# A change to a kernel

A Trainium2 kernel in raw Bass. Each change is traced through the code before it is run; then its result is given, and at the end why.

## The inputs

From the reference program:

~~~python
kernel_name = 'mk_adaln_d2_jaxref_r8_9b3cc8'
~~~

The reference program's inputs, by name, type and shape:

~~~text
L0_attn_x: float32 [4, 1024, 128]
L0_attn_Wq: float32 [128, 128]
L0_attn_Wk: float32 [128, 128]
L0_attn_Wv: float32 [256, 128]
L0_attn_Wg: float32 [256, 128]
L0_attn_Wo: float32 [128, 256]
L0_attn_gnorm_w: float32 [64]
L0_ffn_Wm: float32 [128, 128]
L0_ffn_bm: float32 [128]
L0_ffn_expert_emb: float32 [16, 16]
L0_ffn_W1: float32 [16, 16, 64]
L0_ffn_b1: float32 [16, 64]
L0_ffn_W2: float32 [16, 64, 16]
L0_ffn_b2: float32 [16, 16]
L0_ffn_Wo: float32 [128, 128]
L0_ffn_bo: float32 [128]
L0_c: float32 [4, 128]
L0_wmod: float32 [128, 768]
L1_attn_Q: float32 [64, 128, 16]
L1_attn_K: float32 [64, 128, 16]
L1_attn_V: float32 [64, 128, 16]
L1_attn_W: float32 [128, 64, 16]
L1_ffn_w_gate: float32 [352, 128]
L1_ffn_w_up: float32 [352, 128]
L1_ffn_w_down: float32 [128, 352]
L1_c: float32 [4, 128]
L1_wmod: float32 [128, 768]
~~~

## The kernel

This version passes the check below. Parts that the changes do not touch are left out, as marked.

~~~python
from contextlib import ExitStack
import concourse.bass as bass
from concourse import mybir
F32 = mybir.dt.float32
BF16 = mybir.dt.bfloat16
U32 = mybir.dt.uint32
ALU = mybir.AluOpType
ACT = mybir.ActivationFunctionType
AX_X = mybir.AxisListType.X
ds = bass.ds
B, T, D = 4, 1024, 128
P = 128
TB = T // P
NT = B * TB
GT = 4
GW = GT * P
NG = TB // GT
EPS = 1e-5
RH, RK, RV = 4, 32, 64
RVW = RH * RV
GH, HD, NE, NI = 8, 16, 16, 64
EP = NE // 2
HW = NE * HD // 2
X_PART = (0, 0, 1, 1, 0, 2)
W_PART = (0, 1, 0, 1, 2, 0)
KX = len(X_PART) * HD
KST = KX + 3
AH, AD = 16, 64
AP = AH // 2
FI = 352
FC = (128, 128, 96)
QB = 16
ROUND = 0.5 * 1.5 * 2.0 ** 23
BELOW_HALF = 1.0 - 2.0 ** -23
BIG = 1e30
ONE = 1
def columns(*items):
    at, where = 0, {}
    for name, width in items:
        where[name] = (at, width)
        at += width
    return where, at
CONSTS, CW = columns(("ident", P), ("chunk_decay", 1), ("gnorm", 1), ("causal", P), ("rank", NE), ("pick", 2 * 32),
                     ("b2", 2), ("bm", 1))
R_CONSTS, RCW = columns(("cos", T), ("sin", T), ("decay_mask", RH * P), ("q_decay", P), ("k_decay", P),
                        ("head_block", RVW))
def freed(base, k, ring):
    return base + max(k - ring + 1, 0)
def block_model_kernel(nc, io, out, stop=4):
    ctx = ExitStack()
    with ctx:
        def sem(name):
            return ctx.enter_context(nc.semaphore(name))
        def sems(prefix, names):
            return {n: sem(prefix + n) for n in names.split()}
        def sb(name, shape, dt=F32):
            return ctx.enter_context(nc.sbuf_tensor(name, shape, dt))
        banks = ctx.enter_context(nc.psum_tensor("banks", [P, 8, 512], F32))
# ... lines 59 to 68 left out
        eps = sb("eps", [P, TB])
        eps_sum = sb("eps_sum", [P, RH])
        ARENA = 43500
        arena = sb("arena", [P, ARENA])
        class Carver:
            def __init__(self, at=0):
                self.at = at
            def __call__(self, *dims, dt=F32):
# ... lines 77 to 89 left out
        def cst(name):
            at, width = CONSTS[name]
            return const[:, at:at + width]
        ident = cst("ident")
        ident16 = sb("ident16", [P, P], BF16)
        causal16 = sb("causal16", [P, P], BF16)
        carve = Carver()
        xn = carve(NG, GT, D)
        hT = carve(NG, GW)
        PHASE = carve.at
# ... lines 100 to 104 left out
        OVER = carve.at
# ... lines 106 to 138 left out
        carve3 = Carver(PHASE)
        w_qkv = carve3(3, D)
        w_z = carve3(AP, D)
        q_pair = carve3(T)
        k_pair = carve3(T)
        v_pair = carve3(TB, 2 * AD)
        probs = carve3(4, T)
        probsT = carve3(4, T)
        yT = carve3(AP, T)
        neg_max = carve3(2 * TB)
        denom = carve3(2 * TB)
        inv_den = carve3(2 * TB)
        carve4 = Carver(PHASE)
        FW = GT * FI
# ... lines 153 to 189 left out
        delta = carve(2, D)
        assert carve.at <= W1_AT, carve.at
        def rcst(name):
            at, width = R_CONSTS[name]
            return r_const[:, at:at + width]
        parts_dram = nc.dram_tensor("parts_dram", (2 * B, P, 3, GW), BF16).ap()
        wT_dram = nc.dram_tensor("wT_dram", (2 * B, P, GW), F32).ap()
        delta_g = sb("delta_g", [P, GT, D])
        loaded = sems("loaded_", "const mod x retention experts")
        setup = sems("setup_", "pool tanh twice silu wide mm evac cols abs sign rows wo")
# ... lines 200 to 210 left out
        a = sems("a_", "xn xnT hT w wz q k v q_sb k_sb v_sb s max exp inv norm pT even odd pv y z delta x bn mv")
# ... lines 212 to 217 left out
            def __init__(self, eng, chain_sem):
                self.eng, self.sem, self.base, self.k = eng, chain_sem, 0, 0
            def at(self, base):
                self.base, self.k = base, 0
            def link(self, ins):
                ins.then_inc(self.sem, 1)
                self.k += 1
                self.eng.wait_ge(self.sem, self.base + self.k)
        def bank(n):
            return banks[:, n, :]
        def apart(eng):
            eng.sem_inc(kept_apart, 1)
        def rstd_of_batch(pool, phase, b):
            n = phase * B + b
            cols = ds(b * TB, TB)
            pool.wait_ge(stats_ready, n + 1)
            apart(pool)
            pool.tensor_tensor(rstd[:, cols], meanvar[:, cols, 1], eps[:, :], ALU.add).then_inc(var_ready, 1)
            pool.wait_ge(var_ready, n + 1)
            apart(pool)
            pool.tensor_tensor(rstd[:, cols], rstd[:, cols], minus_half[:, :], ALU.pow).then_inc(rstd_ready, 1)
        def norm_group(dve, phase, sg, b, g):
            if g == 0:
                dve.wait_ge(rstd_ready, phase * B + b + 1)
            dve.wait_ge(sg["xnT"], ONE + freed(NG * b, g, NG))
            for k in range(GT):
                tile = b * TB + g * GT + k
                dve.tensor_scalar(xn[:, g, k, :], x[:, ds(tile, 1), :], meanvar[:, ds(tile, 1), 0],
                                  rstd[:, ds(tile, 1)], ALU.subtract, ALU.mult).then_inc(sg["xn"], 1)
        def transpose_group(pe, sg, b, g, to):
            for k in range(GT):
                pe.wait_ge(sg["xn"], ONE + TB * b + GT * g + k + 1)
                last = pe.transpose(bank(to)[:, k * P:(k + 1) * P], xn[:, g, k, :], ident)
            last.then_inc(sg["xnT"], 1)
        def modulate_group(act, sg, b, g, layer, shift, scale, frm):
            act.wait_ge(sg["xnT"], ONE + NG * b + g + 1)
            apart(act)
            act.activation(hT[:, g, :], bank(frm), ACT.Identity, scale=mod_cols[:, layer, scale, ds(b, 1)],
                           bias=mod_cols[:, layer, shift, ds(b, 1)]).then_inc(sg["hT"], 1)
        def keep_stats(dve, sg, b):
            dve.wait_ge(sg["mv"], ONE + TB * b + TB)
            apart(dve)
            dve.tensor_copy(meanvar[:, ds(TB * b, TB), :], tile_meanvar[:, :, :]).then_inc(stats_ready, 1)
        def update_tile(dve, sg, n, tile, gated, t):
            dve.wait_ge(sg["delta"], ONE + n + 1)
            dve.tensor_tensor(x[:, ds(tile, 1), :], x[:, ds(tile, 1), :], gated, ALU.add).then_inc(sg["x"], 1)
            dve.wait_ge(sg["x"], ONE + n + 1)
            apart(dve)
            dve.bn_stats(tile_stats[:, t, :], x[:, ds(tile, 1), :]).then_inc(sg["bn"], 1)
            dve.wait_ge(sg["bn"], ONE + n + 1)
            apart(dve)
            dve.bn_aggr(tile_meanvar[:, t, :], tile_stats[:, t, :]).then_inc(sg["mv"], 1)
        ROUTE_STEPS = 14
        def split(dve, to, rest, frm, done, base):
            chain = Chain(dve, done)
            chain.at(ONE + base)
            chain.link(dve.tensor_copy(to[:, 0, :], frm))
            chain.link(dve.tensor_tensor(rest, frm, to[:, 0, :], ALU.subtract))
            chain.link(dve.tensor_copy(to[:, 1, :], rest))
            chain.link(dve.tensor_tensor(to[:, 2, :], rest, to[:, 1, :], ALU.subtract))
        def route_group(dve, chain, b, g):
            def by(a):
                return a.rearrange("p (n e) -> p n e", e=NE)
            n = GT * GH
            R = {k: by(v[:, g, :]) for k, v in route.items()}
            m = {k: v[:, g, :] for k, v in small.items()}
            W = {k: v.unsqueeze(2).broadcast_to([P, n, NE]) for k, v in m.items()}
# ... lines 285 to 306 left out
        QUANT_STEPS = 9
        def quantise(dve, chain, to, frm, width):
            def by(v):
                return v.rearrange("p (n q) -> p n q", q=QB)
            def small(v):
                return v[:, 0:width // QB]
            def wide(v):
                return v[:, 0:width // QB].unsqueeze(2).broadcast_to([P, width // QB, QB])
# ... lines 315 to 324 left out
        def update_group(dve, sg, frm, n, b, g, layer, row, last=False):
            group = ds(TB * b + GT * g, GT)
            gates = mod_rows[:, ds(layer * B + b, 1), row, :].broadcast_to([P, GT, D])
            dve.tensor_tensor(delta_g[:, :, :], frm.rearrange("p (k d) -> p k d", k=GT), gates, ALU.mult).then_inc(sg["delta"], 1)
            dve.wait_ge(sg["delta"], ONE + n + 1)
            dve.tensor_tensor(x[:, group, :], x[:, group, :], delta_g[:, :, :], ALU.add).then_inc(sg["x"], 1)
            dve.wait_ge(sg["x"], ONE + n + 1)
            apart(dve)
            if last:
                return
            for k in range(GT):
                dve.bn_stats(tile_stats[:, GT * g + k, :], x[:, ds(TB * b + GT * g + k, 1), :]).then_inc(sg["bn"], 1)
            dve.wait_ge(sg["bn"], ONE + GT * n + GT)
            apart(dve)
            for k in range(GT):
                dve.bn_aggr(tile_meanvar[:, GT * g + k, :], tile_stats[:, GT * g + k, :]).then_inc(sg["mv"], 1)
            if g == NG - 1:
                keep_stats(dve, sg, b)
        PIECES_BEFORE = [sum(2 * (1 + k // GT) for k in range(i)) for i in range(TB + 1)]
        PIECES = PIECES_BEFORE[TB]
        def take_turned(eng, n, i, hh):
            done = a[("even", "odd")[hh]]
            for half in range(1 + i // GT):
                w = min(GW, (i + 1) * P - half * GW)
                eng.wait_ge(a["pT"], ONE + PIECES * n + PIECES_BEFORE[i] + 2 * half + hh + 1)
                if half == 0:
                    eng.wait_ge(a["pv"], ONE + freed(TB * n, i, 2))
                to = probsT[:, 2 * (i % 2) + hh, half * GW:half * GW + w]
                if hh == 0:
                    eng.tensor_copy(to, bank(4)[:, 0:w]).then_inc(done, 1)
                else:
                    eng.activation(to, bank(5)[:, 0:w], ACT.Copy).then_inc(done, 1)
        @block.sync
        def _(sp):
            sp.dma_start(const[:, :], io["const"]).then_inc(loaded["const"], 16)
            sp.dma_start(r_const, io["r_const"]).then_inc(loaded["const"], 16)
            sp.dma_start(cT, io["cT"]).then_inc(loaded["mod"], 16)
            sp.dma_start(wmod[:, 0, :], io["wmod0"]).then_inc(loaded["mod"], 16)
            sp.dma_start(wmod[:, 1, :], io["wmod1"]).then_inc(loaded["mod"], 16)
            for b in range(B):
                sp.dma_start(x[:, b * TB:(b + 1) * TB, :],
# ... lines 366 to 395 left out
                def widen(c2, c):
                    by_expert = wT_dram[ds(c, 1)].rearrange("o (n e) t -> e (o n) t", e=NE // 2)
                    for x8 in range(NE // 2):
                        sp.dma_start(w_wide[x8 * HD:(x8 + 1) * HD, c2, :, :],
                                     by_expert[x8:x8 + 1].broadcast_to([HD, 2 * GH, GW])).then_inc(e[f"wide{c2}"], 16)
# ... lines 401 to 409 left out
            if stop >= 3:
                sp.wait_ge(e["x"], ONE + NG * B)
                sp.dma_start(w_z, io["wz"]).then_inc(a["wz"], 16)
                with sp.Fori(0, B) as b:
                    with sp.Fori(0, AP) as p:
                        sp.wait_ge(a["v"], ONE + AP * b + p)
                        sp.dma_start(w_qkv, io["qkv"][ds(p, 1)].rearrange("o c n d -> (o c) n d")).then_inc(a["w"], 16)
            if stop >= 4:
                sp.wait_ge(f["zero"], ONE + 1)
                for n, name in enumerate(("w_gate", "w_up")):
                    full = 2 * P
                    sp.dma_start(w_raw[:, 3 * P * n:3 * P * n + full].rearrange("p (c k) -> p c k", c=2),
                                 io[name][0:full, :].rearrange("(c p) k -> p c k", p=P)).then_inc(f["w"], 16)
                    sp.dma_start(w_raw[0:FI - full, 3 * P * n + full:3 * P * (n + 1)], io[name][full:FI, :]).then_inc(f["w"], 16)
                sp.dma_start(w_raw[:, 6 * P:6 * P + FI], io["w_down"]).then_inc(f["w"], 16)
# ... lines 425 to 442 left out
        def _(pool):
# ... lines 444 to 446 left out
            pool.memset(eps[:, :], EPS).then_inc(setup["pool"], 1)
            pool.memset(eps_sum[:, :], EPS * RV).then_inc(setup["pool"], 1)
            pool.wait_ge(setup["pool"], 3)
# ... lines 450 to 488 left out
            if stop >= 3:
                with pool.Fori(0, B) as b:
                    rstd_of_batch(pool, 2, b)
                    with pool.Fori(0, AP) as p:
                        for i in range(TB):
                            for hh in range(2):
                                u = 2 * i + hh
                                n = (i + 1) * P
                                pool.wait_ge(a["inv"], ONE + 2 * TB * (AP * b + p) + u + 1)
                                row = probs[:, 2 * (i % 2) + hh, 0:n]
                                pool.tensor_tensor(row, row, inv_den[:, u:u + 1].broadcast_to([P, n]), ALU.mult).then_inc(a["norm"], 1)
            if stop >= 4:
                pool.wait_ge(a["x"], ONE + NG * B)
                pool.memset(w_raw, 0.0).then_inc(f["zero"], 1)
# ... lines 503 to 505 left out
        def _(act):
# ... lines 507 to 551 left out
            if stop >= 2:
# ... lines 553 to 569 left out
                with act.Fori(0, NG * B) as c:
# ... lines 571 to 577 left out
                    act.wait_ge(e["out"], ONE + c)
                    act.activation(combT, bank(6), ACT.Copy).then_inc(e["combT"], 1)
            if stop >= 3:
                with act.Fori(0, B) as b:
                    for g in range(NG):
                        modulate_group(act, a, b, g, 1, 0, 1, g)
                    with act.Fori(0, AP) as p:
                        n = AP * b + p
                        act.wait_ge(a["q"], ONE + n + 1)
                        act.activation(q_pair, banks[:, 0:2, :].rearrange("p n t -> p (n t)"), ACT.Copy, scale=1.0 / (2 * AD)).then_inc(a["q_sb"], 1)
                        act.wait_ge(a["v"], ONE + n + 1)
                        act.activation(v_pair.rearrange("p t v -> p (t v)"), banks[:, 4:6, :].rearrange("p n t -> p (n t)"), ACT.Copy).then_inc(a["v_sb"], 1)
                        for step in range(TB + 2):
                            if step < TB:
                                for hh in range(2):
                                    u = 2 * step + hh
                                    slot = 2 * (step % 2) + hh
                                    w = (step + 1) * P
                                    act.wait_ge(a["max"], ONE + 2 * TB * n + u + 1)
                                    act.wait_ge(a["pT"], ONE + PIECES * n + PIECES_BEFORE[max(step - 1, 0)])
                                    act.activation(probs[:, slot, 0:w], banks[:, 2 * hh:2 * hh + 2, :].rearrange("p n t -> p (n t)")[:, 0:w],
                                                   ACT.Exp, bias=neg_max[:, u:u + 1], accum_out=denom[:, u:u + 1]).then_inc(a["exp"], 1)
                            if 1 <= step <= TB:
                                take_turned(act, n, step - 1, 1)
                            if step in (GT + 1, TB + 1):
                                half = step // TB
                                act.wait_ge(a["pv"], ONE + TB * n + GT * half + GT)
                                if half == 0:
                                    act.wait_ge(a["z"], ONE + 2 * b)
                                apart(act)
                                act.activation(yT[:, ds(p, 1), half * GW:(half + 1) * GW].rearrange("p o t -> p (o t)"), bank(6 + half), ACT.Copy).then_inc(a["y"], 1)
            if stop >= 4:
                for n, (to, width) in enumerate(((gateT, 3 * P), (upT, 3 * P))):
                    act.wait_ge(f["wT"], ONE + n + 1)
                    act.activation(to, bank(n)[:, 0:width], ACT.Copy).then_inc(f["wT_sb"], 1)
                act.wait_ge(f["wT"], ONE + 3)
                act.activation(downT[:, 0:2, :], bank(2)[:, 0:2 * P].rearrange("p (c n) -> p c n", c=2), ACT.Copy).then_inc(f["wT_sb"], 1)
# ... lines 615 to 633 left out
        def _(pe):
# ... lines 635 to 743 left out
                def hidden_unit(cj, u):
                    pe.wait_ge(e["gelu"], ONE + 4 * cj + u + 1)
                    for n in range(2):
                        pair = 2 * u + n
                        last = pe.matmul(bank(2 * (u % 2) + n), w1_stack[0:KST, pair * P:(pair + 1) * P],
                                         stack_flat[0:KST, ds(cj, 1), :].rearrange("k o t -> k (o t)"), start=True, stop=True)
                    last.then_inc(e["hid"], 1)
                def outputs(cj, half):
                    pe.wait_ge(e["gelu"], ONE + 2 + 4 * cj + 2 * half + 2)
                    pe.wait_ge(e["z"], ONE + 2 * cj + half + 1)
                    for n in range(4):
                        last = pe.matmul(bank(4 + half)[32 * n:32 * n + 32, :], w2_pairs[:, 4 * half + n, :],
                                         hidden[:, 2 * half + n // 2, n % 2 * GW:(n % 2 + 1) * GW], start=True, stop=True)
                    last.then_inc(e["mm2"], 1)
                def head_group(cj, last=False):
                    for half in range(2):
                        if not (last and half):
                            for u in range(2):
                                hidden_unit(cj + half, (2 * (1 - half)) + u)
                        outputs(cj, half)
# ... lines 764 to 783 left out
                def chunk(c, c2, last=False):
                    with pe.Fori(0, GH - last) as j:
                        head_group(GH * c + j)
                    if last:
                        head_group(GH * c + GH - 1, last=True)
                    combine(c, c2)
# ... lines 790 to 794 left out
            if stop >= 3:
                pe.wait_ge(e["delta"], ONE + NG * B)
                pe.wait_ge(mask16, 2)
                with pe.Fori(0, B) as b:
                    for g in range(NG):
                        pe.wait_ge(a["delta"], ONE + NG * b)
                        transpose_group(pe, a, b, g, g)
                    with pe.Fori(0, AP) as p:
                        n = AP * b + p
                        pe.wait_ge(a["hT"], ONE + NG * b + NG)
                        pe.wait_ge(a["w"], ONE + 16 * n + 16)
                        pe.wait_ge(a["exp"], ONE + 2 * TB * n)
                        for m, done in enumerate(("q", "k")):
                            for g in range(NG):
                                last = pe.matmul(bank(2 * m + g), w_qkv[:, m, :], hT[:, g, :], start=True, stop=True)
                            last.then_inc(a[done], 1)
                        pe.wait_ge(a["even"], ONE + PIECES // 2 * n)
                        pe.wait_ge(a["odd"], ONE + PIECES // 2 * n)
                        for t in range(TB):
                            last = pe.matmul(bank(4 + t // GT)[:, t % GT * P:(t % GT + 1) * P], hT[:, t // GT, t % GT * P:(t % GT + 1) * P],
                                             w_qkv[:, 2, :], start=True, stop=True)
                        last.then_inc(a["v"], 1)
                        pe.wait_ge(a["q_sb"], ONE + n + 1)
                        pe.wait_ge(a["k_sb"], ONE + n + 1)
                        for step in range(TB + 2):
                            if step < TB:
                                i = step
                                for hh in range(2):
                                    head = slice(hh * AD, (hh + 1) * AD)
                                    if i:
                                        pe.wait_ge(a["exp"], ONE + 2 * TB * n + 2 * (i - 1) + hh + 1)
                                    for at in range(0, (i + 1) * P, GW):
                                        w = min(GW, (i + 1) * P - at)
                                        pe.matmul(bank(2 * hh + at // GW)[:, 0:w], q_pair[head, i * P:(i + 1) * P], k_pair[head, at:at + w],
                                                  start=True, stop=False, skip_group_check=True)
                                    diag = i * P % GW
                                    pe.matmul(bank(2 * hh + i // GT)[:, diag:diag + P], ident16[:, :], causal16[:, :], start=False, stop=True,
                                              skip_group_check=True).then_inc(a["s"], 1)
                            if 2 <= step:
                                i = step - 2
                                if i == 0:
                                    pe.wait_ge(a["v_sb"], ONE + n + 1)
                                if i % GT == 0:
                                    pe.wait_ge(a["y"], ONE + 2 * n)
                                pe.wait_ge(a["even"], ONE + PIECES // 2 * n + PIECES_BEFORE[i + 1] // 2)
                                pe.wait_ge(a["odd"], ONE + PIECES // 2 * n + PIECES_BEFORE[i + 1] // 2)
                                for kk in range(i + 1):
                                    for hh in range(2):
                                        last = pe.matmul(bank(6 + i // GT)[hh * AD:(hh + 1) * AD, i % GT * P:(i % GT + 1) * P],
                                                         v_pair[:, kk, hh * AD:(hh + 1) * AD], probsT[:, 2 * (i % 2) + hh, kk * P:(kk + 1) * P],
                                                         start=(kk == 0), stop=(kk == i), skip_group_check=True)
                                last.then_inc(a["pv"], 1)
                            if 1 <= step <= TB:
                                i = step - 1
                                for half in range(1 + i // GT):
                                    for hh in range(2):
                                        if half == 0:
                                            pe.wait_ge(a["norm"], ONE + 2 * TB * n + 2 * i + hh + 1)
                                        pe.wait_ge(a[("even", "odd")[hh]], ONE + PIECES // 2 * n + PIECES_BEFORE[i] // 2 + half)
                                        if i == 0:
                                            pe.wait_ge(a["v_sb"], ONE + n + 1)
                                        for kk in range(GT * half, min(GT * half + GT, i + 1)):
                                            last = pe.transpose(bank(4 + hh)[:, kk % GT * P:(kk % GT + 1) * P],
                                                                probs[:, 2 * (i % 2) + hh, kk * P:(kk + 1) * P], ident)
                                        last.then_inc(a["pT"], 1)
                    pe.wait_ge(a["wz"], ONE + 16)
                    pe.wait_ge(a["y"], ONE + 2 * AP * b + 2 * AP)
                    pe.wait_ge(a["exp"], ONE + 2 * TB * AP * b + 2 * TB * AP)
                    for t in range(TB):
                        for p in range(AP):
# ... lines 865 to 912 left out
        def _(dve):
# ... lines 914 to 1000 left out
                        dve.tensor_tensor(delta[:, t % 2, :], bank(0)[:, 0:D], mod_rows[:, ds(b, 1), 0, :].rearrange("p o d -> p (o d)"), ALU.mult).then_inc(r["delta"], 1)
# ... lines 1002 to 1031 left out
            if stop >= 3:
                dve.tensor_copy(ident16[:, :], ident).then_inc(mask16, 1)
                dve.tensor_copy(causal16[:, :], cst("causal")).then_inc(mask16, 1)
                with dve.Fori(0, B) as b:
                    for g in range(NG):
                        norm_group(dve, 2, a, b, g)
                    with dve.Fori(0, AP) as p:
                        n = AP * b + p
                        dve.wait_ge(a["k"], ONE + n + 1)
                        dve.tensor_copy(k_pair, banks[:, 2:4, :].rearrange("p n t -> p (n t)")).then_inc(a["k_sb"], 1)
                        for step in range(TB + 1):
                            if step < TB:
                                for hh in range(2):
                                    u = 2 * step + hh
                                    dve.wait_ge(a["s"], ONE + 2 * TB * n + u + 1)
                                    dve.wait_ge(a["exp"], ONE + 2 * TB * n)
                                    dve.tensor_reduce(neg_max[:, u:u + 1], banks[:, 2 * hh:2 * hh + 2, :].rearrange("p n t -> p (n t)")[:, 0:(step + 1) * P],
                                                      AX_X, ALU.max, negate=True).then_inc(a["max"], 1)
                            if step >= 1:
                                take_turned(dve, n, step - 1, 0)
                            if step < TB:
                                for hh in range(2):
                                    u = 2 * step + hh
                                    dve.wait_ge(a["exp"], ONE + 2 * TB * n + u + 1)
                                    dve.wait_ge(a["norm"], ONE + 2 * TB * n)
                                    dve.reciprocal(inv_den[:, u:u + 1], denom[:, u:u + 1]).then_inc(a["inv"], 1)
# ... lines 1058 to 1073 left out
                                              rstd[:, ds(tile, 1)], ALU.subtract, ALU.mult).then_inc(f["xn"], 1)
# ... lines 1075 to 1097 left out
def kernel(**inputs):
# ... lines 1099 to 1101 left out
    def f(name):
        return np.asarray(inputs[name])
    const, r_const = np.zeros((P, CW), np.float32), np.zeros((P, RCW), np.float32)
    def put(name, a):
        to, (at, width) = (const, CONSTS[name]) if name in CONSTS else (r_const, R_CONSTS[name])
        to[:a.shape[0], at:at + width] = a
    inv = (np.float32(1.0) / np.float32(10000.0) ** (np.arange(0, RK, 2, dtype=np.float32) / np.float32(RK))).astype(np.float32)
# ... lines 1109 to 1111 left out
    put("cos", np.tile(cos, (2 * RH, 1)))
    put("sin", np.tile(np.concatenate([-sin, sin]), (RH, 1)))
# ... lines 1114 to 1124 left out
    put("rank", np.tile(NE - np.arange(NE), (P, 1)))
# ... lines 1126 to 1131 left out
    def swapped(w):
        return w.reshape(RH, 2, RK // 2, D)[:, ::-1].reshape(RH * RK, D)
# ... lines 1134 to 1166 left out
    io = {}
    for name in arrays:
        a = np.ascontiguousarray(arrays[name])
        arrays[name] = a
        io[name] = nc.dram_tensor(f"in_{name}", a.shape, mybir.dt.from_np(a.dtype), kind="ExternalInput").ap()
    out = nc.dram_tensor("out_0", (B, T, D), F32, kind="ExternalOutput").ap()
# ... lines 1173 to 1176 left out
~~~

## The check

Each version is built for the chip and then run in the instruction-level simulator with its race detector on. The run must end, and the outputs must be finite and agree with the reference within bounds. A version can fail by a data race, a semaphore race, a deadlock, NaN or inf, wrong values, a read of memory that it has not written, or a refusal by the build. The simulator fills memory that was never written with NaN and refuses most reads of bytes that still belong to an earlier tile. The race detector takes semaphore waits and drains, with what follows from them, as order. Queue order serves between TensorE's matmuls and transposes, except in the row-tile case below; on another engine it does not order a compute instruction's write after an earlier compute instruction's read, whatever the distance. It also counts as data races, when nothing orders them, two engines on one PSUM bank and 32-partition quadrant, reads included; two matmuls from different row tiles of one tiling mode into one bank and quadrant; and two Pool instructions in which different Q7 cores both read or both write the same 16 partitions, the cores being counted from each operand's start partition. A wait on an engine's compute instruction covers its earlier compute instructions. Most reads of SBUF or PSUM bytes last written under another tensor's name are refused, padding included.

## Change 1, to the kernel above

~~~diff
--- before.py
+++ after.py
@@ -66,6 +66,7 @@
         meanvar = sb("meanvar", [P, NT, 2])
         rstd = sb("rstd", [P, NT])
         minus_half = sb("minus_half", [P, TB])
+        minus_one = sb("minus_one", [P, 1])
         eps = sb("eps", [P, TB])
         eps_sum = sb("eps_sum", [P, RH])
         ARENA = 43500
@@ -137,11 +138,11 @@
         g_abs = carve(2 * B, D)
         g_sign = carve(2 * B, D)
         carve3 = Carver(PHASE)
-        w_qkv = carve3(3, D)
+        w_qkv = carve3(2, 3, D)
         w_z = carve3(AP, D)
-        q_pair = carve3(T)
-        k_pair = carve3(T)
-        v_pair = carve3(TB, 2 * AD)
+        q_pair = carve3(2, T)
+        k_pair = carve3(2, T)
+        v_pair = carve3(2, TB, 2 * AD)
         probs = carve3(4, T)
         probsT = carve3(4, T)
         yT = carve3(AP, T)
@@ -208,7 +209,7 @@
         e = sems("e_", "xn xnT hT wm t logits l0 exp parts parts_out0 parts_out1 wT_out0 wT_out1 spread w wT wT_sbuf step ones "
                        "hid gelu mm2 z comb combT out delta x bn mv w1_parts w1_rows wide0 wide1")
         e_route = sem("e_route")
-        a = sems("a_", "xn xnT hT w wz q k v q_sb k_sb v_sb s max exp inv norm pT even odd pv y z delta x bn mv")
+        a = sems("a_", "xn xnT hT w0 w1 wz proj q_sb k_sb v_sb s max exp inv norm pT even odd pv y z delta x bn mv")
         f = sems("f_", "zero w xn rows rows_q rows_qT wq wT wT_sb x_sb up tanh gated hidden hidden_q hT h_sb out delta x")
         mask16 = sem("mask16")
         f_step = sem("f_step")
@@ -342,18 +343,35 @@
                 keep_stats(dve, sg, b)
         PIECES_BEFORE = [sum(2 * (1 + k // GT) for k in range(i)) for i in range(TB + 1)]
         PIECES = PIECES_BEFORE[TB]
-        def take_turned(eng, n, i, hh):
+        def take_turned(eng, n, i, hh, prev):
             done = a[("even", "odd")[hh]]
             for half in range(1 + i // GT):
                 w = min(GW, (i + 1) * P - half * GW)
                 eng.wait_ge(a["pT"], ONE + PIECES * n + PIECES_BEFORE[i] + 2 * half + hh + 1)
                 if half == 0:
-                    eng.wait_ge(a["pv"], ONE + freed(TB * n, i, 2))
+                    eng.wait_ge(a["pv"], ONE + TB * n + i - 1 + (i == 0 and not prev))
                 to = probsT[:, 2 * (i % 2) + hh, half * GW:half * GW + w]
                 if hh == 0:
                     eng.tensor_copy(to, bank(4)[:, 0:w]).then_inc(done, 1)
                 else:
                     eng.activation(to, bank(5)[:, 0:w], ACT.Copy).then_inc(done, 1)
+        PROJECTIONS = (("q", 0), ("k", 0), ("q", 1), ("k", 1), ("v", 0), ("v", 1))
+        TAKEN_BY_SCALAR = (0, 2, 4)
+        def take_projection(eng, n, parity, m, frm):
+            name, g = PROJECTIONS[m]
+            eng.wait_ge(a["proj"], ONE + len(PROJECTIONS) * n + m + 1)
+            to = {"q": q_pair[:, parity, g * GW:(g + 1) * GW], "k": k_pair[:, parity, g * GW:(g + 1) * GW],
+                  "v": v_pair[:, parity, g * GT:(g + 1) * GT, :].rearrange("p t v -> p (t v)")}[name]
+            if m in TAKEN_BY_SCALAR:
+                eng.activation(to, bank(frm), ACT.Copy, scale=1.0 / (2 * AD) if name == "q" else 1.0).then_inc(a[name + "_sb"], 1)
+            else:
+                eng.tensor_copy(to, bank(frm)).then_inc(a[name + "_sb"], 1)
+        def pairs_of_batch(eng, b, pair):
+            pair(AP * b, 0, 0, False, 0)
+            with eng.Fori(0, AP // 2 - 1) as i:
+                pair(AP * b + 2 * i + 1, 2 * i + 1, 1, True, i + 1)
+                pair(AP * b + 2 * i + 2, 2 * i + 2, 0, True, i + 1)
+            pair(AP * b + AP - 1, AP - 1, 1, True, None)
         @block.sync
         def _(sp):
             sp.dma_start(const[:, :], io["const"]).then_inc(loaded["const"], 16)
@@ -410,10 +428,20 @@
             if stop >= 3:
                 sp.wait_ge(e["x"], ONE + NG * B)
                 sp.dma_start(w_z, io["wz"]).then_inc(a["wz"], 16)
+                def load_pair(p, parity):
+                    sp.dma_start(w_qkv[:, parity, :, :], io["qkv"][ds(p, 1)].rearrange("o c n d -> (o c) n d")).then_inc(a[f"w{parity}"], 16)
+                for parity in range(2):
+                    load_pair(parity, parity)
                 with sp.Fori(0, B) as b:
-                    with sp.Fori(0, AP) as p:
-                        sp.wait_ge(a["v"], ONE + AP * b + p)
-                        sp.dma_start(w_qkv, io["qkv"][ds(p, 1)].rearrange("o c n d -> (o c) n d")).then_inc(a["w"], 16)
+                    with sp.Fori(0, AP // 2 - 1) as i:
+                        for parity in range(2):
+                            sp.wait_ge(a["proj"], ONE + len(PROJECTIONS) * (AP * b + 2 * i + parity + 1))
+                            load_pair(2 * i + parity + 2, parity)
+                    for parity in range(2):
+                        sp.wait_ge(a["proj"], ONE + len(PROJECTIONS) * (AP * b + AP - 2 + parity + 1))
+                        load_pair(parity, parity)
+                for parity in range(2):
+                    sp.wait_ge(a[f"w{parity}"], ONE + 16 * (AP // 2 * B + 1))
             if stop >= 4:
                 sp.wait_ge(f["zero"], ONE + 1)
                 for n, name in enumerate(("w_gate", "w_up")):
@@ -444,9 +472,10 @@
             for c in counters:
                 pool.sem_inc(c, ONE)
             pool.memset(minus_half[:, :], -0.5).then_inc(setup["pool"], 1)
+            pool.memset(minus_one[:, :], -1.0).then_inc(setup["pool"], 1)
             pool.memset(eps[:, :], EPS).then_inc(setup["pool"], 1)
             pool.memset(eps_sum[:, :], EPS * RV).then_inc(setup["pool"], 1)
-            pool.wait_ge(setup["pool"], 3)
+            pool.wait_ge(setup["pool"], 4)
             pool.wait_ge(loaded["const"], 32)
             pool.memset(q_block, 0.0).then_inc(r["qzero"], 1)
             with pool.Fori(0, B) as b:
@@ -494,8 +523,10 @@
                             for hh in range(2):
                                 u = 2 * i + hh
                                 n = (i + 1) * P
+                                pool.wait_ge(a["exp"], ONE + 2 * TB * (AP * b + p) + u + 1)
+                                row = probs[:, 2 * (i % 2) + hh, 0:n]
+                                pool.tensor_tensor(inv_den[:, u:u + 1], denom[:, u:u + 1], minus_one[:, :], ALU.pow).then_inc(a["inv"], 1)
                                 pool.wait_ge(a["inv"], ONE + 2 * TB * (AP * b + p) + u + 1)
-                                row = probs[:, 2 * (i % 2) + hh, 0:n]
                                 pool.tensor_tensor(row, row, inv_den[:, u:u + 1].broadcast_to([P, n]), ALU.mult).then_inc(a["norm"], 1)
             if stop >= 4:
                 pool.wait_ge(a["x"], ONE + NG * B)
@@ -581,31 +612,40 @@
                 with act.Fori(0, B) as b:
                     for g in range(NG):
                         modulate_group(act, a, b, g, 1, 0, 1, g)
-                    with act.Fori(0, AP) as p:
-                        n = AP * b + p
-                        act.wait_ge(a["q"], ONE + n + 1)
-                        act.activation(q_pair, banks[:, 0:2, :].rearrange("p n t -> p (n t)"), ACT.Copy, scale=1.0 / (2 * AD)).then_inc(a["q_sb"], 1)
-                        act.wait_ge(a["v"], ONE + n + 1)
-                        act.activation(v_pair.rearrange("p t v -> p (t v)"), banks[:, 4:6, :].rearrange("p n t -> p (n t)"), ACT.Copy).then_inc(a["v_sb"], 1)
-                        for step in range(TB + 2):
-                            if step < TB:
-                                for hh in range(2):
-                                    u = 2 * step + hh
-                                    slot = 2 * (step % 2) + hh
-                                    w = (step + 1) * P
-                                    act.wait_ge(a["max"], ONE + 2 * TB * n + u + 1)
-                                    act.wait_ge(a["pT"], ONE + PIECES * n + PIECES_BEFORE[max(step - 1, 0)])
-                                    act.activation(probs[:, slot, 0:w], banks[:, 2 * hh:2 * hh + 2, :].rearrange("p n t -> p (n t)")[:, 0:w],
-                                                   ACT.Exp, bias=neg_max[:, u:u + 1], accum_out=denom[:, u:u + 1]).then_inc(a["exp"], 1)
-                            if 1 <= step <= TB:
-                                take_turned(act, n, step - 1, 1)
-                            if step in (GT + 1, TB + 1):
-                                half = step // TB
-                                act.wait_ge(a["pv"], ONE + TB * n + GT * half + GT)
-                                if half == 0:
-                                    act.wait_ge(a["z"], ONE + 2 * b)
-                                apart(act)
-                                act.activation(yT[:, ds(p, 1), half * GW:(half + 1) * GW].rearrange("p o t -> p (o t)"), bank(6 + half), ACT.Copy).then_inc(a["y"], 1)
+                    def take_y(n, p, half):
+                        act.wait_ge(a["pv"], ONE + TB * n + GT * half + GT)
+                        apart(act)
+                        act.activation(yT[:, ds(p, 1), half * GW:(half + 1) * GW].rearrange("p o t -> p (o t)"), bank(6 + half),
+                                       ACT.Copy).then_inc(a["y"], 1)
+                    def pair(n, p, parity, prev, next_turn):
+                        for step in range(TB):
+                            for hh in range(2):
+                                u = 2 * step + hh
+                                w = (step + 1) * P
+                                act.wait_ge(a["max"], ONE + 2 * TB * n + u + 1)
+                                turned = PIECES_BEFORE[step - 1] if step else (PIECES_BEFORE[TB - 1] - PIECES if prev else 0)
+                                act.wait_ge(a["pT"], ONE + PIECES * n + turned)
+                                act.activation(probs[:, 2 * (step % 2) + hh, 0:w], banks[:, 2 * hh:2 * hh + 2, :].rearrange("p n t -> p (n t)")[:, 0:w],
+                                               ACT.Exp, bias=neg_max[:, u:u + 1], accum_out=denom[:, u:u + 1]).then_inc(a["exp"], 1)
+                            if next_turn is not None and step == TB - 2:
+                                take_projection(act, n + 1, 1 - parity, 0, 6)
+                            if step:
+                                take_turned(act, n, step - 1, 1, prev)
+                            elif prev:
+                                take_turned(act, n - 1, TB - 1, 1, True)
+                            if prev and step == 1:
+                                take_y(n - 1, p - 1, 1)
+                            if step == GT + 1:
+                                take_y(n, p, 0)
+                            if next_turn is not None and step >= TB - 2:
+                                take_projection(act, n + 1, 1 - parity, 2 * (step - TB + 3), 6)
+                        if next_turn is None:
+                            take_turned(act, n, TB - 1, 1, True)
+                            take_y(n, p, 1)
+                    act.wait_ge(a["z"], ONE + 2 * b)
+                    for m in TAKEN_BY_SCALAR:
+                        take_projection(act, AP * b, 0, m, 2 + m)
+                    pairs_of_batch(act, b, pair)
             if stop >= 4:
                 for n, (to, width) in enumerate(((gateT, 3 * P), (upT, 3 * P))):
                     act.wait_ge(f["wT"], ONE + n + 1)
@@ -799,64 +839,91 @@
                     for g in range(NG):
                         pe.wait_ge(a["delta"], ONE + NG * b)
                         transpose_group(pe, a, b, g, g)
-                    with pe.Fori(0, AP) as p:
-                        n = AP * b + p
-                        pe.wait_ge(a["hT"], ONE + NG * b + NG)
-                        pe.wait_ge(a["w"], ONE + 16 * n + 16)
-                        pe.wait_ge(a["exp"], ONE + 2 * TB * n)
-                        for m, done in enumerate(("q", "k")):
-                            for g in range(NG):
-                                last = pe.matmul(bank(2 * m + g), w_qkv[:, m, :], hT[:, g, :], start=True, stop=True)
-                            last.then_inc(a[done], 1)
-                        pe.wait_ge(a["even"], ONE + PIECES // 2 * n)
-                        pe.wait_ge(a["odd"], ONE + PIECES // 2 * n)
-                        for t in range(TB):
-                            last = pe.matmul(bank(4 + t // GT)[:, t % GT * P:(t % GT + 1) * P], hT[:, t // GT, t % GT * P:(t % GT + 1) * P],
-                                             w_qkv[:, 2, :], start=True, stop=True)
-                        last.then_inc(a["v"], 1)
-                        pe.wait_ge(a["q_sb"], ONE + n + 1)
-                        pe.wait_ge(a["k_sb"], ONE + n + 1)
-                        for step in range(TB + 2):
-                            if step < TB:
-                                i = step
-                                for hh in range(2):
-                                    head = slice(hh * AD, (hh + 1) * AD)
-                                    if i:
-                                        pe.wait_ge(a["exp"], ONE + 2 * TB * n + 2 * (i - 1) + hh + 1)
-                                    for at in range(0, (i + 1) * P, GW):
-                                        w = min(GW, (i + 1) * P - at)
-                                        pe.matmul(bank(2 * hh + at // GW)[:, 0:w], q_pair[head, i * P:(i + 1) * P], k_pair[head, at:at + w],
-                                                  start=True, stop=False, skip_group_check=True)
-                                    diag = i * P % GW
-                                    pe.matmul(bank(2 * hh + i // GT)[:, diag:diag + P], ident16[:, :], causal16[:, :], start=False, stop=True,
-                                              skip_group_check=True).then_inc(a["s"], 1)
-                            if 2 <= step:
-                                i = step - 2
-                                if i == 0:
-                                    pe.wait_ge(a["v_sb"], ONE + n + 1)
-                                if i % GT == 0:
-                                    pe.wait_ge(a["y"], ONE + 2 * n)
-                                pe.wait_ge(a["even"], ONE + PIECES // 2 * n + PIECES_BEFORE[i + 1] // 2)
-                                pe.wait_ge(a["odd"], ONE + PIECES // 2 * n + PIECES_BEFORE[i + 1] // 2)
-                                for kk in range(i + 1):
-                                    for hh in range(2):
-                                        last = pe.matmul(bank(6 + i // GT)[hh * AD:(hh + 1) * AD, i % GT * P:(i % GT + 1) * P],
-                                                         v_pair[:, kk, hh * AD:(hh + 1) * AD], probsT[:, 2 * (i % 2) + hh, kk * P:(kk + 1) * P],
-                                                         start=(kk == 0), stop=(kk == i), skip_group_check=True)
-                                last.then_inc(a["pv"], 1)
-                            if 1 <= step <= TB:
-                                i = step - 1
-                                for half in range(1 + i // GT):
-                                    for hh in range(2):
-                                        if half == 0:
-                                            pe.wait_ge(a["norm"], ONE + 2 * TB * n + 2 * i + hh + 1)
-                                        pe.wait_ge(a[("even", "odd")[hh]], ONE + PIECES // 2 * n + PIECES_BEFORE[i] // 2 + half)
-                                        if i == 0:
-                                            pe.wait_ge(a["v_sb"], ONE + n + 1)
-                                        for kk in range(GT * half, min(GT * half + GT, i + 1)):
-                                            last = pe.transpose(bank(4 + hh)[:, kk % GT * P:(kk % GT + 1) * P],
-                                                                probs[:, 2 * (i % 2) + hh, kk * P:(kk + 1) * P], ident)
-                                        last.then_inc(a["pT"], 1)
+                    def project(n, turn, parity, m, to):
+                        name, g = PROJECTIONS[m]
+                        if m == 0:
+                            pe.wait_ge(a[f"w{parity}"], ONE + 16 * turn + 16)
+                        which = "qkv".index(name)
+                        if name != "v":
+                            last = pe.matmul(bank(to), w_qkv[:, parity, which, :], hT[:, g, :], start=True, stop=True)
+                        else:
+                            for k in range(GT):
+                                last = pe.matmul(bank(to)[:, k * P:(k + 1) * P], hT[:, g, k * P:(k + 1) * P], w_qkv[:, parity, which, :],
+                                                 start=True, stop=True)
+                        last.then_inc(a["proj"], 1)
+                    def project_next(n, turn, parity, m):
+                        if m == 0:
+                            pe.wait_ge(a["y"], ONE + 2 * (n - 1) + 1)
+                        else:
+                            name, g = PROJECTIONS[m - 1]
+                            pe.wait_ge(a[name + "_sb"], ONE + 2 * n + g + 1)
+                        project(n, turn, parity, m, 6)
+                    def scores_of(n, parity, i, prev):
+                        if i % GT == 0:
+                            pe.wait_ge(a["q_sb"], ONE + 2 * n + i // GT + 1)
+                            pe.wait_ge(a["k_sb"], ONE + 2 * n + i // GT + 1)
+                        for hh in range(2):
+                            head = slice(hh * AD, (hh + 1) * AD)
+                            if i or prev:
+                                pe.wait_ge(a["exp"], ONE + 2 * TB * n + 2 * (i - 1) + hh + 1)
+                            for at in range(0, (i + 1) * P, GW):
+                                w = min(GW, (i + 1) * P - at)
+                                pe.matmul(bank(2 * hh + at // GW)[:, 0:w], q_pair[head, parity, i * P:(i + 1) * P], k_pair[head, parity, at:at + w],
+                                          start=True, stop=False, skip_group_check=True)
+                            diag = i * P % GW
+                            pe.matmul(bank(2 * hh + i // GT)[:, diag:diag + P], ident16[:, :], causal16[:, :], start=False, stop=True,
+                                      skip_group_check=True).then_inc(a["s"], 1)
+                    def values_of(n, parity, i):
+                        if i == 0:
+                            pe.wait_ge(a["v_sb"], ONE + 2 * n + 2)
+                        if i == GT:
+                            pe.wait_ge(a["y"], ONE + 2 * n)
+                        pe.wait_ge(a["even"], ONE + PIECES // 2 * n + PIECES_BEFORE[i + 1] // 2)
+                        pe.wait_ge(a["odd"], ONE + PIECES // 2 * n + PIECES_BEFORE[i + 1] // 2)
+                        for kk in range(i + 1):
+                            for hh in range(2):
+                                last = pe.matmul(bank(6 + i // GT)[hh * AD:(hh + 1) * AD, i % GT * P:(i % GT + 1) * P],
+                                                 v_pair[:, parity, kk, hh * AD:(hh + 1) * AD], probsT[:, 2 * (i % 2) + hh, kk * P:(kk + 1) * P],
+                                                 start=(kk == 0), stop=(kk == i), skip_group_check=True)
+                        last.then_inc(a["pv"], 1)
+                    def turn_probs(n, i):
+                        for half in range(1 + i // GT):
+                            for hh in range(2):
+                                if half == 0:
+                                    pe.wait_ge(a["norm"], ONE + 2 * TB * n + 2 * i + hh + 1)
+                                pe.wait_ge(a[("even", "odd")[hh]], ONE + PIECES // 2 * n + PIECES_BEFORE[i] // 2 + half)
+                                for kk in range(GT * half, min(GT * half + GT, i + 1)):
+                                    last = pe.transpose(bank(4 + hh)[:, kk % GT * P:(kk % GT + 1) * P],
+                                                        probs[:, 2 * (i % 2) + hh, kk * P:(kk + 1) * P], ident)
+                                last.then_inc(a["pT"], 1)
+                    def pair(n, p, parity, prev, next_turn):
+                        for step in range(TB):
+                            def next_piece(slot):
+                                if next_turn is not None and step >= TB - 2:
+                                    project_next(n + 1, AP // 2 * b + next_turn, 1 - parity, 3 * (step - TB + 2) + slot)
+                            scores_of(n, parity, step, prev)
+                            next_piece(0)
+                            if step >= 2:
+                                values_of(n, parity, step - 2)
+                            elif prev:
+                                values_of(n - 1, 1 - parity, TB - 2 + step)
+                            next_piece(1)
+                            if step >= 1:
+                                if step == 1 and not prev:
+                                    pe.wait_ge(a["q_sb"], ONE + 2 * n + 2)
+                                    pe.wait_ge(a["k_sb"], ONE + 2 * n + 2)
+                                turn_probs(n, step - 1)
+                            elif prev:
+                                turn_probs(n - 1, TB - 1)
+                            next_piece(2)
+                        if next_turn is None:
+                            values_of(n, parity, TB - 2)
+                            turn_probs(n, TB - 1)
+                            values_of(n, parity, TB - 1)
+                    pe.wait_ge(a["hT"], ONE + NG * b + NG)
+                    for m in range(len(PROJECTIONS)):
+                        project(AP * b, AP // 2 * b, 0, m, 2 + m)
+                    pairs_of_batch(pe, b, pair)
                     pe.wait_ge(a["wz"], ONE + 16)
                     pe.wait_ge(a["y"], ONE + 2 * AP * b + 2 * AP)
                     pe.wait_ge(a["exp"], ONE + 2 * TB * AP * b + 2 * TB * AP)
@@ -1035,26 +1102,27 @@
                 with dve.Fori(0, B) as b:
                     for g in range(NG):
                         norm_group(dve, 2, a, b, g)
-                    with dve.Fori(0, AP) as p:
-                        n = AP * b + p
-                        dve.wait_ge(a["k"], ONE + n + 1)
-                        dve.tensor_copy(k_pair, banks[:, 2:4, :].rearrange("p n t -> p (n t)")).then_inc(a["k_sb"], 1)
-                        for step in range(TB + 1):
-                            if step < TB:
-                                for hh in range(2):
-                                    u = 2 * step + hh
-                                    dve.wait_ge(a["s"], ONE + 2 * TB * n + u + 1)
-                                    dve.wait_ge(a["exp"], ONE + 2 * TB * n)
-                                    dve.tensor_reduce(neg_max[:, u:u + 1], banks[:, 2 * hh:2 * hh + 2, :].rearrange("p n t -> p (n t)")[:, 0:(step + 1) * P],
-                                                      AX_X, ALU.max, negate=True).then_inc(a["max"], 1)
-                            if step >= 1:
-                                take_turned(dve, n, step - 1, 0)
-                            if step < TB:
-                                for hh in range(2):
-                                    u = 2 * step + hh
-                                    dve.wait_ge(a["exp"], ONE + 2 * TB * n + u + 1)
-                                    dve.wait_ge(a["norm"], ONE + 2 * TB * n)
-                                    dve.reciprocal(inv_den[:, u:u + 1], denom[:, u:u + 1]).then_inc(a["inv"], 1)
+                    def pair(n, p, parity, prev, next_turn):
+                        for step in range(TB):
+                            for hh in range(2):
+                                u = 2 * step + hh
+                                dve.wait_ge(a["s"], ONE + 2 * TB * n + u + 1)
+                                dve.tensor_reduce(neg_max[:, u:u + 1], banks[:, 2 * hh:2 * hh + 2, :].rearrange("p n t -> p (n t)")[:, 0:(step + 1) * P],
+                                                  AX_X, ALU.max, negate=True).then_inc(a["max"], 1)
+                            if next_turn is not None and step >= TB - 2:
+                                take_projection(dve, n + 1, 1 - parity, 2 * (step - TB + 2) + 1, 6)
+                            if step:
+                                take_turned(dve, n, step - 1, 0, prev)
+                            elif prev:
+                                take_turned(dve, n - 1, TB - 1, 0, True)
+                        if next_turn is not None:
+                            take_projection(dve, n + 1, 1 - parity, 5, 6)
+                        else:
+                            take_turned(dve, n, TB - 1, 0, True)
+                    for m in range(len(PROJECTIONS)):
+                        if m not in TAKEN_BY_SCALAR:
+                            take_projection(dve, AP * b, 0, m, 2 + m)
+                    pairs_of_batch(dve, b, pair)
                     for g in range(NG):
                         dve.wait_ge(a["z"], ONE + NG * b + g + 1)
                         update_group(dve, a, bank(g), NG * b + g, b, g, 1, 0)
~~~

### Trace

1. Hunks, in order:
   - `minus_one` [P,1] is added.
   - `w_qkv`, `q_pair`, `k_pair` and `v_pair` get two parities.
   - Semaphores `w q k v` become `w0 w1 proj`.
   - `take_turned` gets a new `pv` formula. `take_projection` and `pairs_of_batch` are new.
   - SP prefetches per parity and ends with waits on `w0`/`w1`.
   - Pool's memset count goes to 4, and Pool computes the reciprocal by `pow`.
   - ACT, PE and DVE pair bodies now overlap pair n's end with n+1's start. Projections use banks 2..7 at batch start and bank 6 otherwise.

2. Space. Start PHASE=2048 words. w_qkv 768, w_z 1024, q/k/v 2048 each, probs and probsT 4096 each, yT 8192 and 48 small reach about 26.5k of 43500 words. Three-dimensional carving already serves `carve(NG, GT, D)`. It fits. Semaphores fall by one.

3. Weight loads. Per parity: 1 initial, then per batch 3 in the loop and 1 after, so 1+16=17. The final wait is 16*(4*4+1)=16*17, which agrees. PE waits `16 * turn + 16`. Pair p=0 uses turn 4b, p=1 uses 4b+0, p=2 uses 4b+1, p=7 uses 4b+3, which matches the load order. Is a buffer overwritten while being read? SP waits `proj` for all six projections of pair 2i+parity, and PE had already waited for that parity's previous load, so two loads never share one semaphore in flight.

4. Batch start. q0,k0,q1,k1,v0,v1 go to banks 2..7. PE has waited all `y` and `exp` of the batch before, and `values_of` waited all even/odd, so those banks are free; for b=0 it waited `e["delta"]` and `hT`. Scores step 0 writes banks 0 and 2 after q_sb, k_sb ≥ 2n+1, so bank 2 is empty; step 4 reaches bank 3 after k0 is taken. `turn_probs` on banks 4, 5 follows the waits for 2n+2. Values follow v_sb 2n+2, which frees 6 and 7. Bank 0 was read by `modulate_group`, covered by `hT`.

5. Does `v_sb`, raised by ACT and DVE, race? At batch start only 2n+2 is awaited, needing both. In `project_next` m=5 waits 2n+1; DVE's v1 increment depends on m=5 itself, so only ACT's v0 can meet it. No semaphore race.

6. Bank 6 within a pair. m=0 waits y ≥ 2(next-1)+1, which is `take_y(n, p, 0)` at ACT step 5. Each later m waits for the previous take. `values_of(n+1, ., 0)` waits both v takes. Bank 7: i=4 waits y ≥ 2n, the second half of n-1, taken at ACT step 1. ACT and DVE reads of bank 6 alternate through PE's waits, so they never meet.

7. Deadlock at steps 6 and 7.
   - PE: scores6, m0, values4, m1, turn5, m2, scores7, m3, values5, m4, turn6, m5.
   - ACT: exp6, m0, turned5, m2, exp7, turned6, m4.
   - DVE: max6, m1, turned5, max7, m3, turned6, m5.
   - m1 needs ACT m0, after exp6, which needs max6 and pT of i=4: ready. turn5's second half needs turned5 half 0, and each taker's earlier item is already issued by PE. m3 needs ACT m2, after turned5: fine. m5 needs ACT m4, after turned6: fine.
   - Next step 0: PE scores0, values(n-1,6), turn(n-1,7); ACT exp0 then turned7; DVE max0 then turned7. Step 1: values(n-1,7) precedes turn(n,0). The last pair drains as values6, turn7, values7. No cycle.

8. Probs and probsT slots. PIECES_BEFORE is 0,2,4,6,8,12,16,20,24. exp step 0 with prev waits 24(n-1)+20, so i=6 is turned, the slot's previous user. Step 1 waits 24n, covering i=7; step 2 waits +2, covering i=0. `pv` waits 8n+i-1: i=0 gives 8n-1 (values 6 of n-1); i=7 gives 8n+6 (values 5). Without prev, i=0 waits 8n. Each covers the reader two back.

9. Removed `exp` wait on DVE: can neg_max be overwritten before ACT read it? For u=0, `s` follows PE's exp ≥ 16n-1, which covers u=14 and so the old u=0; u=1 follows 16n. At batch start PE has waited all exps. Closed.

10. Pool. `pow` reads `denom` after exp. inv_den[u] is rewritten while an earlier Pool read exists, and queue order does not serve. The chain is norm(n-1,u), PE's norm wait, pT, ACT's pT wait, exp(n,u), Pool's exp wait. It covers both inv_den and denom. The row multiply waits `inv`. SBUF operands suit GpSimd, and `pow` already runs there. `minus_one` is covered by the count of 4; other waits on `setup["pool"]` in left-out lines cannot be judged.

11. Parity reuse. q/k/v of n+1 overwrite n-1's. Scores of n-1 and values(n-1,7) precede the projection on PE, and the takers wait `proj`. The TensorE account in the Trainium skill has matmuls completing in program order, so this is sound. yT is rewritten only after `z` 2b, now awaited ahead of the batch.

12. The last prefetch. After batch 3, SP loads pairs 0 and 1 into `w_qkv` though nobody uses them. SP waits both before the `f["w"]` loads. Pool's `memset(w_raw, 0.0)` waits only `a["x"]`, which does not include that DMA's completion; in the old code PE had awaited every load. Do w_raw and words 2048..2815 overlap? The lines that place w_raw are left out, so no race is shown. Users of `f["w"]` are ordered behind SP's waits.

13. Weighing: slots, banks, counters and the recycle chains of the printed lines all close, and no cycle appears. The riskiest printed access is the reuse of bank 6 for the next pair's projections, closed by `pe.wait_ge(a["y"], ONE + 2 * (n - 1) + 1)` and the per-piece takes. The residual risk is the unread prefetch against an early write of the next phase at an unseen address, which would be a data race. A pass is expected.

Verdict before the run: it passes the check (chance of passing: 66 in 100).

### Result

The version failed with a data race.

~~~text
RaceCondition: Single-core race (core 0)
WRITE(arena) without proper synchronization with prior op WRITE(arena) that updates a_w0 to 273, but this WRITE only waited on a_w0 >= 257. The prior op is SDMA packets on HWDGE queue of SP (qSPDynamicHW) engines 0,1,2,3,4,5,6,7,8,9,10,11,12,13,14,15 (#189 on engine 0).
Prior Instruction I-408 :  SP DMACopy wait:S[a_proj]>=R[SP_tmp_405] out=[dt.float32@arena_set+2048:[[43500, 128], [1, 384]]] in=[dt.float32@in_qkv_set:[[384, 128], [1, 384]]] queue=qSPDynamicHW mode=Copy oob_is_err=True cce_op=AluOpType.bypass single_packet=False ant_dge_precooked=True  update:S[a_w0]+=16
Current Instruction I-912 :  PL Memset wait:S[a_x]>=9 out=[dt.float32@arena_set+2048:[[43500, 128], [1, 1120]]] mode=Const constant=0  update:S[f_zero]++1
~~~

## Trying a fix

Step 12 names this fault. I-408 is the last `load_pair` on `w0`, raising it to 273; I-912 is `pool.memset(w_raw, 0.0)`, at arena word 2048 for 1120 words, ordered only to 257. Pool is to wait for both final counts, since parity 1 at 2432..2815 overlaps too.

~~~diff
--- before.py
+++ after.py
@@ -531,4 +531,6 @@
             if stop >= 4:
                 pool.wait_ge(a["x"], ONE + NG * B)
+                for parity in range(2):
+                    pool.wait_ge(a[f"w{parity}"], ONE + 16 * (AP // 2 * B + 1))
                 pool.memset(w_raw, 0.0).then_inc(f["zero"], 1)
                 with pool.Fori(0, B) as b:
~~~

Each parity gets 17 loads, so 1 + 16 * 17 = 273 is reached exactly and the memset then follows every load of both buffers. SP issues those loads before it waits for `f["zero"]`, so Pool's new waits close no cycle. SP's own waits stay. The remaining risk is a second fault later in the last phase, or values out of bounds, that the race hid; the printed chains give no sign of one. Chance of passing: 86 in 100.

The patched version passed the check.

The run confirms that the named race was the fault in the way and that no other fails the check; the patched version was not run on a chip. The patch cures it: Pool now waits for both buffers' last loads. It keeps the prefetch and gives up only the memset's freedom to start before those loads land. By the printed waits, peeling the last batch's two unread loads would also serve, with SP's counts lowered; neither that nor either wait alone was run.

## Why change 1 failed

The deciding rule is in the Trainium skill's DMA page: only the full completion semaphore says that data has landed. Before the change TensorE awaited each load through `ONE + 16 * n + 16`, and Pool's wait on `a["x"]` carried that order. A chip has the same unordered writes. A load that lands after the memset would overwrite zeros. The `f["w"]` loads, behind SP's waits, rewrite those bytes except partitions 96 to 127 of the two blocks `w_raw[0:FI - full, ...]`. Whether those zeros reach an output rests on left-out lines. The loads are issued well before the memset, so harm is possible but likely rare (not run).

The trace in hindsight. Step 12 reached the right pair and closed it wrongly, with "no race is shown". Printed lines pointed to the overlap, which only the message settles, since the line that places `w_raw` is left out: `carve3 = Carver(PHASE)` and `carve4 = Carver(PHASE)` start at the same word, `w_qkv` is carved first there, and SP's new closing waits hint that later code reuses those bytes. The remark that users of `f["w"]` stand behind SP's waits was true but beside the point, because the memset comes before those loads.

Step 3 counted the 17 loads and said the final wait "agrees". It did not ask which engine waits, nor compare that count with TensorE's last wait. Step 13 named this race as the residual risk and still forecast a pass. The patched version adds the order that step 12 saw missing.

To carry over. When a prefetch adds loads that no compute instruction consumes, compare each load semaphore's final value with the highest value awaited by the chain leading to the next write or read of those bytes. A wait on the issuing engine orders another engine's write only where that write is itself ordered after the wait.
